# A change to a kernel

A Trainium2 kernel in raw Bass. Each change is traced through the code before it is run; then its result is given, and at the end why.

## The inputs

From the reference program:

~~~python
kernel_name = 'mk_hybrid_d1_jaxref_r8_a1f707'
~~~

The reference program's inputs, by name, type and shape:

~~~text
L0_attn_a_x: float32 [8, 512, 128]
L0_attn_a_Wq: float32 [128, 128]
L0_attn_a_Wk: float32 [128, 128]
L0_attn_a_Wv: float32 [128, 128]
L0_attn_a_g_scale: float32 []
L0_attn_b_Wq: float32 [128, 1024]
L0_attn_b_Wk: float32 [128, 1024]
L0_attn_b_Wv: float32 [128, 1024]
L0_attn_b_Wo: float32 [1024, 128]
L0_attn_b_rel_bias_table: float32 [32, 16]
L0_ffn_w_router: float32 [128, 8]
L0_ffn_w1: float32 [8, 128, 512]
L0_ffn_b1: float32 [8, 512]
L0_ffn_w2: float32 [8, 512, 128]
L0_ffn_b2: float32 [8, 128]
~~~

## The kernel

This version passes the check below. Parts that the changes do not touch are left out, as marked.

~~~python
import math
from contextlib import ExitStack
import numpy as np
import concourse.bass as bass
from concourse import mybir
F32 = mybir.dt.float32
F32R = mybir.dt.float32r
BF16 = mybir.dt.bfloat16
I32 = mybir.dt.int32
ALU = mybir.AluOpType
ACT = mybir.ActivationFunctionType
AX = mybir.AxisListType
P = 128
B, S, D = 8, 512, 128
TB = S // P
NT = B * TB
N_TOK = B * S
HEADS = 16
DA = D // HEADS
VW = 32
DH = 64
PAIRS = HEADS // 2
GROUPS = HEADS // 4
HID = 512
HC = HID // P
E_N, TOPK = 8, 2
# ... lines 27 to 34 left out
REL = 1024
WREL = S + (TB - 1) * P
class Signal:
    BASE = 1
    made = []
    def __init__(self, sem, per, primed=True):
        self.sem, self.per, self.base = sem, per, self.BASE if primed else 0
        if primed:
            Signal.made.append(self)
    def at(self, b, k):
        return self.base + b * self.per + k
# ... lines 46 to 48 left out
def wait(eng, signal, b, k):
    eng.wait_ge(signal.sem, signal.at(b, k))
class Chain:
    def __init__(self, eng, sem):
        self.eng, self.sem, self.n = eng, sem, 0
# ... lines 54 to 89 left out
def setup(nc, g, sem):
# ... lines 91 to 94 left out
    with ExitStack() as mem:
# ... lines 96 to 98 left out
        table = mem.enter_context(nc.sbuf_tensor("bias_table", [BUCKETS, HEADS], F32))
        rows = mem.enter_context(nc.sbuf_tensor("bias_rows", [HEADS, REL], F32))
        rows_ps = mem.enter_context(nc.psum_tensor("bias_rows_ps", [HEADS, REL], F32))
# ... lines 102 to 130 left out
        def _(pe):
            pe.wait_ge(table_in, 32)
            for q in range(2):
                last = nc.tensor.matmul(rows_ps[:, q * 512:q * 512 + 512], table[:, :],
# ... lines 135 to 152 left out
def attention_a(nc, g, sem):
    ctx = ExitStack()
    with ctx:
# ... lines 156 to 163 left out
        xT = sb("xT_a", [D, S])
# ... lines 165 to 188 left out
        o_ps = ps("o_ps", S)
# ... lines 190 to 194 left out
        xT_ready = Signal(sem("xT_ready_a"), 1)
        qk_ps = Signal(sem("qk_ps"), 1)
# ... lines 197 to 199 left out
        v_ready = Signal(sem("v_ready"), GROUPS)
# ... lines 201 to 204 left out
        rest_ready = Signal(sem("rest_ready"), 1)
# ... lines 206 to 209 left out
        NCH = 32
        AT_PE = [3, 7, 11, 17]
        AT_ACT = [5, 9, 13, 20, 23]
        s_ready = Signal(sem("s_ready"), NCH)
        p_ready = Signal(sem("p_ready"), NCH)
        av_done = Signal(sem("av_done"), 8)
# ... lines 216 to 218 left out
        res_done = Signal(sem("res_done_a"), 4)
# ... lines 220 to 222 left out
        def _(sp):
# ... lines 224 to 235 left out
                sp.sem_inc(g["passed_sp"], 1)
            def stacks(grp):
                r, heads = 3 * DA, slice(4 * grp, 4 * grp + 4)
                for m in range(3):
                    sp.dma_start(k_stack[m * r:(m + 1) * r, heads, :],
                                 k_dram[:, :, heads, :].rearrange("n d h t -> (n d) h t")).then_inc(stacks_in[grp].sem, 16)
                    sp.dma_start(q_stack[m * r:(m + 1) * r, heads, :],
                                 q_dram[m:m + 3, :, heads, :].rearrange("n d h t -> (n d) h t")).then_inc(stacks_in[grp].sem, 16)
# ... lines 244 to 246 left out
            with sp.Fori(0, B - 1) as b:
                for grp in range(GROUPS):
                    wait(sp, stacks_in[grp], b, 16 * 6)
                    sp.sem_inc(g["passed_sp"], 1)
                parts_to_dram(b + 1)
                for grp in range(GROUPS):
                    wait(sp, s_ready, b, 8 * grp + 8)
                    stacks(grp)
        @block.gpsimd
        def _(pool):
# ... lines 257 to 263 left out
            def move_v(grp):
                heads = slice(4 * grp, 4 * grp + 4)
                nc.gpsimd.tensor_copy(v_ext[:, :, heads, 0:DA], v_stage[:, :, heads, :]).then_inc(v_ready.sem, 1)
# ... lines 267 to 270 left out
            with pool.Fori(0, B - 1) as b:
                norm_pool(nc, pool, g, ln, lnb, b + 1)
                wait(pool, v_staged, b + 1, 1)
                for grp in range(GROUPS):
                    wait(pool, av_done, b, 2 * grp + 2)
                    pool.sem_inc(g["passed_pool"], 1)
                    move_v(grp)
        @block.scalar
        def _(act):
            act.wait_ge(w_ps, 1)
            nc.scalar.activation(w3[:, :], t_ps[:, 0:3 * D], ACT.Copy).then_inc(w_ready, 1)
            act.wait_ge(gs_step, 2)
            def prepare(b, stage):
                if stage == 0:
                    wait(act, xT_ps, b, 1)
                    nc.scalar.activation(xT[:, :], aux_ps[:, 0:S], ACT.Copy).then_inc(xT_ready.sem, 1)
                elif stage == 1:
                    wait(act, v_ps, b, 1)
                    wait(act, v_ready, 0, b * GROUPS)
                    nc.scalar.activation(v_stage[:, :, :, :],
                                         aux_ps[:, S:2 * S].rearrange("p (t h d) -> p t h d", t=TB, h=HEADS),
                                         ACT.Copy).then_inc(v_staged.sem, 1)
                elif stage == 2:
                    wait(act, qk_ps, b, 1)
                    nc.scalar.activation(squares[:, :], aux_ps[:, :], ACT.Square).then_inc(sq_ready.sem, 1)
                elif stage == 3:
                    wait(act, qkT_ps, b, 1)
                    wait(act, parts_out, 0, b * parts_out.per)
                    nc.scalar.activation(parts[:, 0, :, :], aux_ps[:, :].rearrange("p (n t) -> p n t", n=2),
                                         ACT.Copy).then_inc(hi_ready.sem, 1)
                else:
                    wait(act, rest_ready, b, 1)
                    nc.scalar.activation(parts[:, 1, :, :], rest[:, :].rearrange("p (n t) -> p n t", n=2),
                                         ACT.Copy).then_inc(mid_ready.sem, 1)
            def attend(b, more):
                for c in range(NCH):
                    q = c // 4
                    wait(act, s_ready, b, c + 1)
                    if c % 4 == 0:
                        if q >= 2:
                            wait(act, av_done, b, q - 1)
                        else:
                            wait(act, av_done, 0, b * 8)
# ... lines 314 to 323 left out
        def _(dve):
# ... lines 325 to 328 left out
            def prepare(b, stage):
# ... lines 330 to 332 left out
                elif stage == 1:
# ... lines 334 to 351 left out
                    nc.vector.tensor_tensor(qk_unit[:, :, :].rearrange("p t (n d) -> p (t n) d", d=DA),
                                            aux_ps[:, :].rearrange("p (n d) -> p n d", d=DA),
                                            inv_norms[:, :].unsqueeze(2).to_broadcast([P, TB * 2 * HEADS, DA]),
                                            ALU.mult).then_inc(unit_ready.sem, 1)
                else:
                    wait(dve, hi_ready, b, 1)
                    nc.vector.tensor_tensor(rest[:, :], aux_ps[:, :],
                                            parts[:, 0, :, :].rearrange("p n t -> p (n t)"),
                                            ALU.subtract).then_inc(rest_ready.sem, 1)
# ... lines 361 to 364 left out
            def attend(b, grp):
                wait(dve, av_done, b, 2 * grp + 2)
                nc.vector.tensor_copy(o_sb[:, :], o_ps[:, :]).then_inc(o_copied.sem, 1)
# ... lines 368 to 376 left out
                nc.vector.tensor_tensor(x_part, x_part, o_norm[:, :, :, :].rearrange("p t h d -> p t (h d)"),
                                        ALU.add).then_inc(res_done.sem, 1)
            for stage in range(3):
                prepare(0, stage)
            with dve.Fori(0, B - 1) as b:
# ... lines 382 to 388 left out
            for grp in range(GROUPS):
                attend(B - 1, grp)
        @block.tensor
        def _(pe):
            pe.wait_ge(w_in, 48)
            for n in range(3):
                last = nc.tensor.transpose(t_ps[:, n * P:(n + 1) * P], w_raw[:, n, :], g["ident"][:, :])
            last.then_inc(w_ps, 1)
            pe.wait_ge(w_ready, 1)
            def prepare(b, stage):
                if stage == 0:
                    wait(pe, ln.ready, b, TB)
                    wait(pe, lo_ready, 0, b)
                    for i in range(TB):
                        last = nc.tensor.transpose(aux_ps[:, i * P:(i + 1) * P], xn[:, i, :], g["ident"][:, :])
                    last.then_inc(xT_ps.sem, 1)
                elif stage == 1:
                    wait(pe, xT_ready, b, 1)
                    for i in range(TB):
                        last = nc.tensor.matmul(aux_ps[:, S + i * D:S + (i + 1) * D], xT[:, i * P:(i + 1) * P],
                                                w3[:, 2 * D:3 * D], start=True, stop=True)
                    last.then_inc(v_ps.sem, 1)
                elif stage == 2:
                    wait(pe, v_staged, b, 1)
                    for i in range(TB):
                        last = nc.tensor.matmul(aux_ps[:, i * 2 * D:(i + 1) * 2 * D], xT[:, i * P:(i + 1) * P],
                                                w3[:, 0:2 * D], start=True, stop=True)
                    last.then_inc(qk_ps.sem, 1)
                else:
                    wait(pe, unit_ready, b, 1)
                    for n in range(2):
                        for i in range(TB):
                            last = nc.tensor.transpose(aux_ps[:, n * S + i * P:n * S + (i + 1) * P],
                                                       qk_unit[:, i, n * D:(n + 1) * D], g["ident"][:, :])
                    last.then_inc(qkT_ps.sem, 1)
            def scores(b, c):
                q, hh = c // 4, c % 4
                grp, half = q // 2, q % 2
                head = grp * 4 + hh
                if c % 8 == 0:
                    wait(pe, stacks_in[grp], b, 16 * 6)
                if c >= 2:
                    wait(pe, p_ready, b, c - 1)
                for n in range(2):
                    kt = half * 2 + n
                    last = nc.tensor.matmul(score_ps[c % 2][:, n * S:(n + 1) * S],
                                            k_stack[:, head, kt * P:(kt + 1) * P], q_stack[:, head, :],
                                            start=True, stop=True)
                last.then_inc(s_ready.sem, 1)
            def values(b, q, part):
                grp, half, n = q // 2, q % 2, part // 2
                if part == 0:
                    wait(pe, p_ready, b, 4 * q + 4)
                    if half == 0:
                        wait(pe, v_ready, b, grp + 1)
                        if grp >= 1:
                            wait(pe, o_copied, b, grp)
                for hh in (2 * (part % 2), 2 * (part % 2) + 1):
                    last = nc.tensor.matmul(o_ps[hh * VW:(hh + 1) * VW, :],
                                            v_ext[:, half * 2 + n, grp * 4 + hh, :],
                                            probs[q % 2][:, hh, n * S:(n + 1) * S],
                                            start=(half == 0 and n == 0), stop=(half == 1 and n == 1),
                                            skip_group_check=True)
                if part == 3:
                    last.then_inc(av_done.sem, 1)
            def to_tokens(b, grp):
# ... lines 455 to 459 left out
                for i in range(TB):
                    last = nc.tensor.transpose(t_ps[:, i * P:(i + 1) * P], o_sb[:, i * P:(i + 1) * P],
                                               g["ident"][:, :])
                last.then_inc(oT_ps.sem, 1)
            def attend(b, more):
                for q in range(9):
                    if q >= 3 and q % 2 == 1:
                        to_tokens(b, (q - 3) // 2)
                    for part in range(4):
                        if q < 8:
                            scores(b, 4 * q + part)
                        if q >= 1:
                            values(b, q - 1, part)
                        if more and 4 * q + part in AT_PE:
                            prepare(b + 1, AT_PE.index(4 * q + part))
# ... lines 475 to 477 left out
            with pe.Fori(0, B - 1) as b:
                attend(b, True)
            attend(B - 1, False)
def route(nc, g, sem, f):
    ctx = ExitStack()
    with ctx:
# ... lines 484 to 491 left out
        xT = sb("xT", [D, S])
# ... lines 493 to 499 left out
        before = [wide("before0"), wide("before1")]
# ... lines 501 to 513 left out
        xT_ps, xT_ready = Signal(sem(f"xT_ps_r{f}"), 1), Signal(sem(f"xT_ready_r{f}"), 1)
# ... lines 515 to 527 left out
        def _(act):
            with act.Fori(0, B) as b:
                wait(act, xT_ps, b, 1)
                nc.scalar.activation(xT[:, :], T_ps[:, :], ACT.Copy).then_inc(xT_ready.sem, 1)
                for k in range(TOPK):
                    nc.scalar.activation(rows[k][:, bass.ds(b * TB, TB), 0:D], xn[:, :, :],
                                         ACT.Copy).then_inc(rows_ready.sem, 1)
                wait(act, l_ps, b, 1)
                nc.scalar.activation(logits[:, bass.ds(b * TB, TB), :],
                                     L_ps[:, :].rearrange("p (t e) -> p t e", e=E_N),
                                     ACT.Copy).then_inc(l_ready.sem, 1)
# ... lines 539 to 541 left out
        def _(pe):
            pe.wait_ge(w_in, 16)
            with pe.Fori(0, B) as b:
                wait(pe, ln.ready, b, TB)
                wait(pe, xT_ready, 0, b)
                for i in range(TB):
                    last = nc.tensor.transpose(T_ps[:, i * P:(i + 1) * P], xn[:, i, :], g["ident"][:, :])
                last.then_inc(xT_ps.sem, 1)
                wait(pe, xT_ready, b, 1)
                wait(pe, l_ready, 0, b)
                for i in range(TB):
                    last = nc.tensor.matmul(L_ps[:, i * E_N:(i + 1) * E_N], xT[:, i * P:(i + 1) * P],
                                            w_router[:, :], start=True, stop=True)
                last.then_inc(l_ps.sem, 1)
# ... lines 556 to 558 left out
            nc.tensor.matmul(C_ps[:, :], g["ones"][:, :], before[1][:, :, :].rearrange("p t e -> p (t e)"),
                             start=False, stop=True).then_inc(cnt_ps, 1)
        @block.vector
        def _(dve):
            with dve.Fori(0, B) as b:
# ... lines 564 to 573 left out
            wait(dve, l_ready, 0, B)
# ... lines 575 to 577 left out
            for values, m, oh in ((ex, m1, oh1), (ex2, m2, oh2)):
                ch.link(V.tensor_reduce(m[:, :], values[:, :, :], AX.X, ALU.max))
                ch.link(V.tensor_tensor(eq[:, :, :], values[:, :, :], over_e(m), ALU.is_equal))
# ... lines 581 to 583 left out
                if values is ex:
# ... lines 585 to 587 left out
            ch.step(V.memset(before[0][:, 0:1, :], 0.0))
            ch.link(V.tensor_copy(before[0][:, 1:NT, :], chosen[:, 0:NT - 1, :]))
            src = 0
            for sh in (1, 2, 4, 8, 16):
                a, c = before[src], before[1 - src]
# ... lines 593 to 601 left out
            for k, m in enumerate((m1, m2)):
# ... lines 603 to 605 left out
            for k, oh in enumerate((oh1, oh2)):
# ... lines 607 to 615 left out
        def _(pool):
# ... lines 617 to 622 left out
            with pool.Fori(0, B) as b:
# ... lines 624 to 631 left out
def experts(nc, g, sem, f):
    ctx = ExitStack()
    with ctx:
# ... lines 635 to 638 left out
        two = range(2)
# ... lines 640 to 652 left out
        o_ps = [Signal(sem(f"o_ps{f}{n}"), 1) for n in two]
# ... lines 654 to 661 left out
        def _(sp):
            prime(sp)
            with sp.Fori(0, E_N // 2) as pair:
                for n in two:
# ... lines 666 to 670 left out
                    sp.dma_start(b1[n][:, :], g["b1"].rearrange("e (c p) -> e p c", p=P)[e], allow_slow_non_contiguous=True).then_inc(loaded[n].sem, 16)
                    sp.dma_start(b2[n][:, :], g["b2"][e].unsqueeze(0).to_broadcast([P, D])).then_inc(loaded[n].sem, 16)
        @block.tensor
        def _(pe):
            with pe.Fori(0, E_N // 2) as pair:
                for n in two:
# ... lines 677 to 679 left out
                    for c in range(CT):
                        last = nc.tensor.transpose(T_ps[:, c * P:(c + 1) * P], rows[n][:, c, 0:D], g["ident"][:, :])
                    last.then_inc(rT_ps.sem, 1)
# ... lines 683 to 689 left out
                    for c in range(CT):
                        for m in range(HC):
                            last = nc.tensor.matmul(O_ps[n][:, c * D:(c + 1) * D], hT[:, m, c * P:(c + 1) * P],
                                                    w2[n][:, m, :], start=(m == 0), stop=(m == HC - 1))
                    last.then_inc(o_ps[n].sem, 1)
        @block.scalar
        def _(act):
            with act.Fori(0, E_N // 2) as pair:
                for n in two:
                    e = pair * 2 + n
                    wait(act, rT_ps, e, 1)
                    nc.scalar.activation(rT[:, :], T_ps[:, 0:CAP], ACT.Copy).then_inc(rT_ready.sem, 1)
                    wait(act, o_ps[1 - n], 0, pair + n)
# ... lines 703 to 707 left out
        def _(dve):
            with dve.Fori(0, E_N // 2) as pair:
                for n in two:
                    wait(dve, freed[n], 0, pair)
                    wait(dve, o_ps[n], pair, 1)
# ... lines 713 to 719 left out
        def _(pool):
            for e in range(E_N):
# ... lines 722 to 728 left out
                if e >= 1:
                    pool.wait_ge(sent[1 - n], 16 * CT * ((e + 1) // 2))
                    pool.sem_inc(freed[1 - n].sem, 1)
            pool.wait_ge(sent[1], 16 * CT * (E_N // 2))
def combine(nc, g, sem, f, last):
    with ExitStack() as ctx:
# ... lines 735 to 737 left out
        y_d = g["y_pairs"][f].rearrange("(b t p k) d -> b p t k d", b=B, t=TB, k=TOPK)
        @block.sync
        def _(sp):
            for b in range(B):
# ... lines 742 to 746 left out
        def _(dve):
            for b in range(B):
# ... lines 749 to 754 left out
        def _(act):
            if last:
                for b in range(B):
# ... lines 758 to 760 left out
                act.wait_ge(x_out, 16 * B)
def attention_b(nc, g, sem):
    ctx = ExitStack()
    with ctx:
# ... lines 765 to 768 left out
        two = range(2)
# ... lines 770 to 773 left out
        xT = sb("xT_b", [D, S])
        wq = sb("wq", [D, HEADS * DH])
        wk = sb("wk", [D, HEADS * DH])
        wv = sb("wv", [D, HEADS * DH])
        wo = sb("wo", [P, PAIRS, D])
        bias = sb("bias", [P, HEADS, WREL])
        v = sb("v_b", [P, TB, HEADS * DH])
        q_both = [[sb(f"q_both{n}{s}", [P, S], F32R) for s in two] for n in two]
        k_high = [[sb(f"k_high{n}{s}", [P, S], F32R) for s in two] for n in two]
        k_rest = [[sb(f"k_rest{n}{s}", [P, S], F32R) for s in two] for n in two]
        q_rest = [sb(f"q_rest{n}", [P, S], F32R) for n in two]
# ... lines 785 to 789 left out
        inv = [sb(f"inv{n}", [P, 2, TB]) for n in two]
        inv_row = [sb(f"inv_row{n}", [P, S]) for n in two]
        pT = [sb(f"pT{n}", [P, TB, S]) for n in two]
        ctxT = sb("ctxT", [P, PAIRS, S])
        s_ps = [ps(f"s_ps{n}", S) for n in two]
        p_ps = [ps(f"p_ps{n}", S) for n in two]
        o_ps = ps("o_psb", S)
        q_ps = [ps(f"q_ps{n}", S) for n in two]
        y_ps = ps("y_ps", S)
        w_in, bias_in = sem("wb_in"), sem("bias_in")
# ... lines 800 to 822 stand in the diff
            for dst, name in ((wq, "b_Wq"), (wk, "b_Wk"), (wv, "b_Wv")):
                sp.dma_start(dst[:, :], g[name]).then_inc(w_in, 16)
            sp.dma_start(wo[:, :, :], g["b_Wo"].rearrange("(n p) d -> p n d", p=P)).then_inc(w_in, 16)
            flat = g["bias_skew"].rearrange("h p r -> h (p r)")
            for h in range(HEADS):
                row = flat[h, P - 1:P - 1 + P * (REL - 1)].rearrange("(p r) -> p r", r=REL - 1)[:, 0:WREL]
# ... lines 829 to 851 stand in the diff
            def inverse_rows(b, n):
# ... lines 853 to 859 stand in the diff
                    wait(pool, ctx_ready, b, n - 1)
                else:
# ... lines 862 to 916 stand in the diff
                else:
                    wait(pe, biased_ready, 0, b * NQ)
                q_i = q_both[n % 2][s][:, i * P:(i + 1) * P]
                nc.tensor.matmul(s_ps[c % 2][:, :], q_i, k_high[n % 2][s][:, :], start=True, stop=False)
                nc.tensor.matmul(s_ps[c % 2][:, :], q_i, k_rest[n % 2][s][:, :], start=False, stop=True).then_inc(s_ready.sem, 1)
            def turn(b, h, kt):
                c = h * TB + kt
                if kt == 0:
                    wait(pe, p_ready, b, (h + 1) * TB)
                if c >= 2:
                    wait(pe, pT_ready, b, c - 1)
                else:
                    wait(pe, pT_ready, 0, b * NQ)
                for i in range(TB):
# ... lines 931 to 985 stand in the diff
                wait(act, xT_ps, b, 1)
                nc.scalar.activation(xT[:, :], y_ps[:, :], ACT.Copy).then_inc(xT_ready.sem, 1)
# ... lines 988 to 1009 stand in the diff
                        else:
                            wait(act, inv_ready, 0, b * PAIRS)
                nc.scalar.activation(probs[h % 2][:, i, :], biased[c % 2][:, :], ACT.Exp,
                                     bias=neg_top[h % 2][:, i:i + 1],
                                     accum_out=sums[(h // 2) % 2][:, h % 2, i:i + 1]).then_inc(p_ready.sem, 1)
# ... lines 1015 to 1074 stand in the diff
                    wait(dve, p_ready, b, c - 1)
                else:
                    wait(dve, p_ready, 0, b * NQ)
                wait(dve, s_ready, b, c + 1)
                dve.sem_inc(g["passed"], 1)
                off = (TB - 1 - i) * P
                nc.vector.tensor_tensor_reduce(out=biased[c % 2][:, :], in0=s_ps[c % 2][:, :],
                                               in1=bias[:, h, off:off + S], scale=1.0, scalar=-3.0e38,
                                               op0=ALU.add, op1=ALU.max,
                                               accum_out=top[h % 2][:, i:i + 1]).then_inc(biased_ready.sem, 1)
                wait(dve, biased_ready, b, c + 1)
                nc.vector.tensor_scalar(neg_top[h % 2][:, i:i + 1], top[h % 2][:, i:i + 1], -1.0, None,
                                        ALU.mult).then_inc(neg_ready.sem, 1)
            def invert(b, n):
                wait(dve, p_ready, b, (2 * n + 2) * TB)
                nc.vector.reciprocal(inv[n % 2][:, :, :], sums[n % 2][:, :, :]).then_inc(inv_ready.sem, 1)
            def finish(b, n):
# ... lines 1092 to 1125 stand in the diff
        def sem(name):
            return ctx.enter_context(nc.semaphore(name))
        def sb(name, shape, dt=F32):
            return ctx.enter_context(nc.sbuf_tensor(name, shape, dt))
        g["x_res"] = sb("x_res", [P, NT, D])
        g["ident"] = sb("ident", [P, P])
        g["ones"] = sb("ones_sq", [P, P])
        g["upper"] = sb("upper", [P, P])
        g["neg_half"] = sb("neg_half", [P, 8])
        g["scratch"] = sb("const_flag", [P, 1])
        g["consts_ready"] = sem("consts_ready")
        g["passed"] = sem("passed")
        g["passed_sp"] = sem("passed_sp")
        g["passed_pool"] = sem("passed_pool")
        g["bias_skew"] = nc.dram_tensor("bias_skew", (HEADS, P, REL), F32, kind="Internal").ap()
        g["q_parts"] = nc.dram_tensor("q_parts", (5, DA, HEADS, S), BF16, kind="Internal").ap()
        g["k_parts"] = nc.dram_tensor("k_parts", (3, DA, HEADS, S), BF16, kind="Internal").ap()
        g["inv_rows"] = nc.dram_tensor("inv_rows", (PAIRS, 2, TB, P), F32, kind="Internal").ap()
# ... lines 1144 to 1166 left out
def kernel(**inputs):
# ... lines 1168 to 1180 left out
    g["out"] = nc.dram_tensor("out_0", (B, S, D), F32, kind="ExternalOutput").ap()
# ... lines 1182 to 1184 left out
~~~

## The check

Each version is built for the chip and then run in the instruction-level simulator with its race detector on. The run must end, and the outputs must be finite and agree with the reference within bounds. A version can fail by a data race, a semaphore race, a deadlock, NaN or inf, wrong values, a read of memory that it has not written, or a refusal by the build. The simulator fills memory that was never written with NaN and refuses most reads of bytes that still belong to an earlier tile.

## Change 1, to the kernel above

~~~diff
--- before.py
+++ after.py
@@ -800,23 +800,33 @@
         xT_ps, xT_ready = Signal(sem("xT_ps_b"), 1), Signal(sem("xT_ready_b"), 1)
         v_ps, v_ready = Signal(sem("v_ps_b"), 2 * TB), Signal(sem("v_ready_b"), 2 * TB)
         qk_ps = Signal(sem("qk_ps_b"), 2 * PAIRS)
-        high_ready = Signal(sem("high_ready"), 4 * PAIRS)
-        rest_ready = Signal(sem("rest_ready_b"), 3 * PAIRS)
+        high_ready = Signal(sem("high_ready"), 2 * PAIRS)
+        rest_ready = Signal(sem("rest_ready_b"), 5 * PAIRS)
         halves_in = [Signal(sem(f"halves_in{n}"), 16 * 6 * PAIRS // 2) for n in two]
         NQ = HEADS * TB
         s_ready, biased_ready = Signal(sem("s_ready_b"), NQ), Signal(sem("biased_ready"), NQ)
         neg_ready = Signal(sem("neg_ready"), NQ)
         p_ready = Signal(sem("p_ready_b"), NQ)
         pT_ps, pT_ready = Signal(sem("pT_ps"), NQ), Signal(sem("pT_ready"), NQ)
-        av_done = Signal(sem("av_done_b"), PAIRS)
+        av_done = Signal(sem("av_done_b"), TB * PAIRS)
         inv_ready = Signal(sem("inv_ready"), PAIRS)
         inv_out = Signal(sem("inv_out"), 16 * PAIRS, primed=False)
         inv_in = Signal(sem("inv_in"), 32 * PAIRS, primed=False)
         ctx_ready = Signal(sem("ctx_ready"), PAIRS)
         y_done, res_done = Signal(sem("y_done_b"), 1), Signal(sem("res_done_b"), 1)
         block = ctx.enter_context(nc.Block())
+        def place(b, h, more):
+            if h < 0 or (h >= HEADS and not more):
+                return None
+            return (b, h) if h < HEADS else (b + 1, h - HEADS)
+        def pair_at(b, n, more):
+            if n < 0 or (n >= PAIRS and not more):
+                return None
+            return (b, n) if n < PAIRS else (b + 1, n - PAIRS)
         def other(s):
             return slice((1 - s) * DH, (2 - s) * DH)
+        def own(s):
+            return slice(s * DH, (s + 1) * DH)
         @block.sync
         def _(sp):
             prime(sp)
@@ -829,23 +839,29 @@
                 sp.dma_start(bias[:, h, :], row).then_inc(bias_in, 16)
             def halves(b, n):
                 m = n % 2
-                wait(sp, rest_ready, b, 3 * n + 1)
+                wait(sp, rest_ready, b, 5 * n + 2)
                 sp.sem_inc(g["passed_sp"], 1)
                 for s in two:
-                    own = other(1 - s)
-                    sp.dma_start(q_both[m][s][other(s), :].bitcast(F32), q_rest[m][own, :].bitcast(F32)).then_inc(halves_in[m].sem, 16)
-                wait(sp, rest_ready, b, 3 * n + 3)
+                    sp.dma_start(q_both[m][s][other(s), :].bitcast(F32),
+                                 q_rest[m][own(s), :].bitcast(F32)).then_inc(halves_in[m].sem, 16)
+                wait(sp, rest_ready, b, 5 * n + 3)
                 sp.sem_inc(g["passed_sp"], 1)
                 for s in two:
-                    own = other(1 - s)
-                    for t in (k_high, k_rest):
-                        sp.dma_start(t[m][s][other(s), :].bitcast(F32), t[m][s][own, :].bitcast(F32)).then_inc(halves_in[m].sem, 16)
-            halves(0, 0)
+                    sp.dma_start(k_high[m][s][other(s), :].bitcast(F32),
+                                 k_high[m][s][own(s), :].bitcast(F32)).then_inc(halves_in[m].sem, 16)
+                wait(sp, rest_ready, b, 5 * n + 5)
+                sp.sem_inc(g["passed_sp"], 1)
+                for s in two:
+                    sp.dma_start(k_rest[m][s][other(s), :].bitcast(F32),
+                                 k_rest[m][s][own(s), :].bitcast(F32)).then_inc(halves_in[m].sem, 16)
+            for n in range(3):
+                halves(0, n)
             with sp.Fori(0, B - 1) as b:
-                for n in range(1, PAIRS):
+                for n in range(3, PAIRS):
                     halves(b, n)
-                halves(b + 1, 0)
-            for n in range(1, PAIRS):
+                for n in range(3):
+                    halves(b + 1, n)
+            for n in range(3, PAIRS):
                 halves(B - 1, n)
         @block.gpsimd
         def _(pool):
@@ -853,7 +869,8 @@
                 wait(pool, inv_ready, b, n + 1)
                 pool.sem_inc(g["passed_pool"], 1)
                 row = g["inv_rows"][n]
-                pool.dma_start(row.rearrange("s t p -> p s t"), inv[n % 2][:, :, :], allow_slow_non_contiguous=True).then_inc(inv_out.sem, 16)
+                pool.dma_start(row.rearrange("s t p -> p s t"), inv[n % 2][:, :, :],
+                               allow_slow_non_contiguous=True).then_inc(inv_out.sem, 16)
                 wait(pool, inv_out, b, 16 * (n + 1))
                 pool.sem_inc(g["passed_pool"], 1)
                 if n >= 2:
@@ -862,55 +879,49 @@
                     wait(pool, ctx_ready, 0, b * PAIRS)
                 pool.sem_inc(g["passed_pool"], 1)
                 for s in two:
-                    pool.dma_start(inv_row[n % 2][s * DH:(s + 1) * DH, :],
+                    pool.dma_start(inv_row[n % 2][own(s), :],
                                    row[s].rearrange("t p -> (t p)").unsqueeze(0).to_broadcast([DH, S])).then_inc(inv_in.sem, 16)
             norm_pool(nc, pool, g, ln, lnb, 0)
+            inverse_rows(0, 0)
             with pool.Fori(0, B - 1) as b:
-                for n in range(PAIRS):
+                for n in range(1, PAIRS):
                     inverse_rows(b, n)
-                    if n == 0:
+                    if n == 3:
                         norm_pool(nc, pool, g, ln, lnb, b + 1)
-            for n in range(PAIRS):
+                inverse_rows(b + 1, 0)
+            for n in range(1, PAIRS):
                 inverse_rows(B - 1, n)
         @block.tensor
         def _(pe):
             pe.wait_ge(w_in, 64)
-            def rows_T(b, done):
+            def rows_T(b, first=False):
                 wait(pe, ln.ready, b, TB)
-                wait(pe, res_done, 0, done)
+                if not first:
+                    wait(pe, v_ready, b - 1, 2 * TB)
                 for i in range(TB):
                     last = nc.tensor.transpose(y_ps[:, i * P:(i + 1) * P], xn[:, i, :], g["ident"][:, :])
                 last.then_inc(xT_ps.sem, 1)
-            def make_v(b, m, first=False):
-                if m == 0 and not first:
-                    wait(pe, rest_ready, b - 1, 3 * PAIRS - 2)
-                elif m == 1 and not first:
-                    wait(pe, rest_ready, b - 1, 3 * PAIRS)
-                elif m == TB and not first:
-                    wait(pe, rest_ready, b, 1)
-                elif m == TB + 1 and not first:
-                    wait(pe, rest_ready, b, 3)
-                elif m >= 2:
-                    wait(pe, v_ready, b, m - 1)
+            def make_v(b, m):
+                if m == 0:
+                    wait(pe, xT_ready, b, 1)
+                elif m == TB:
+                    wait(pe, res_done, 0, b)
+                    wait(pe, v_ready, b, m)
+                else:
+                    wait(pe, v_ready, b, m)
                 i, half = m % TB, m // TB
-                nc.tensor.matmul(q_ps[m % 2][:, :], xT[:, i * P:(i + 1) * P], wv[:, half * S:(half + 1) * S],
+                nc.tensor.matmul(y_ps[:, :], xT[:, i * P:(i + 1) * P], wv[:, half * S:(half + 1) * S],
                                  start=True, stop=True).then_inc(v_ps.sem, 1)
-            def project(b, n, first=False):
-                for part, w in enumerate((wq, wk)):
-                    if n == 0 and not first:
-                        wait(pe, v_ready, b, TB - 1 + part)
-                    elif n <= 1:
-                        wait(pe, v_ready, b, 2 * TB - 1 + part)
-                        if n == 1:
-                            wait(pe, rest_ready, b, 1 + 2 * part)
-                    else:
-                        wait(pe, rest_ready, b, 3 * (n - 1) + 1 + 2 * part)
-                    nc.tensor.matmul(q_ps[part][:, :], w[:, n * P:(n + 1) * P], xT[:, :],
-                                     start=True, stop=True).then_inc(qk_ps.sem, 1)
+            def project(b, n, part, first=False):
+                if n >= 1:
+                    wait(pe, rest_ready, b, 5 * (n - 1) + 2 + 3 * part)
+                elif not first:
+                    wait(pe, rest_ready, b - 1, 5 * (PAIRS - 1) + 2 + 3 * part)
+                nc.tensor.matmul(q_ps[part][:, :], (wq, wk)[part][:, n * P:(n + 1) * P], xT[:, :],
+                                 start=True, stop=True).then_inc(qk_ps.sem, 1)
             def scores(b, h, i):
                 n, s, c = h // 2, h % 2, h * TB + i
                 if i == 0 and s == 0:
-                    wait(pe, high_ready, b, 4 * n + 4)
                     wait(pe, halves_in[n % 2], b, 16 * 6 * (n // 2 + 1))
                 if c >= 2:
                     wait(pe, biased_ready, b, c - 1)
@@ -931,55 +942,69 @@
                     last = nc.tensor.transpose(p_ps[c % 2][:, i * P:(i + 1) * P],
                                                probs[h % 2][:, i, kt * P:(kt + 1) * P], g["ident"][:, :])
                 last.then_inc(pT_ps.sem, 1)
-            def values(b, n):
-                wait(pe, pT_ready, b, (2 * n + 2) * TB)
-                if n >= 1:
-                    wait(pe, ctx_ready, b, n)
-                for kt in range(TB):
-                    for s in two:
-                        h = 2 * n + s
-                        last = nc.tensor.matmul(o_ps[s * DH:(s + 1) * DH, :], v[:, kt, h * DH:(h + 1) * DH],
-                                                pT[s][:, kt, :], start=(kt == 0), stop=(kt == TB - 1),
-                                                skip_group_check=True)
+            def values(b, n, kt):
+                if kt == 0:
+                    if n >= 1:
+                        wait(pe, ctx_ready, b, n)
+                    else:
+                        wait(pe, ctx_ready, 0, b * PAIRS)
+                wait(pe, pT_ready, b, (2 * n + 1) * TB + kt + 1)
+                if n % (PAIRS // 2) == 0 and kt == 0:
+                    wait(pe, v_ready, b, TB if n == 0 else 2 * TB)
+                for s in two:
+                    h = 2 * n + s
+                    last = nc.tensor.matmul(o_ps[s * DH:(s + 1) * DH, :], v[:, kt, h * DH:(h + 1) * DH],
+                                            pT[s][:, kt, :], start=(kt == 0), stop=(kt == TB - 1),
+                                            skip_group_check=True)
                 last.then_inc(av_done.sem, 1)
-            def batch(b, more):
-                for h in range(HEADS + 1):
+            def output(b, j, more):
+                if j == 0:
+                    wait(pe, ctx_ready, b, PAIRS)
+                    if more:
+                        wait(pe, v_ready, b + 1, TB)
+                    else:
+                        wait(pe, v_ready, b, 2 * TB)
+                i = j // 2
+                for n in range(PAIRS // 2 * (j % 2), PAIRS // 2 * (j % 2 + 1)):
+                    last = nc.tensor.matmul(y_ps[:, i * D:(i + 1) * D], ctxT[:, n, i * P:(i + 1) * P], wo[:, n, :],
+                                            start=(n == 0), stop=(n == PAIRS - 1))
+                if j == 2 * TB - 1:
+                    last.then_inc(y_done.sem, 1)
+            v_first = {(12, 1): 0, (12, 3): 1, (13, 1): 2, (14, 1): 3}
+            v_second = {(5, 1): 4, (5, 3): 5, (6, 1): 6, (6, 3): 7}
+            def stream(b, heads, more):
+                for h in heads:
                     for i in range(TB):
-                        if h < HEADS:
-                            scores(b, h, i)
-                        if i == 0 and h % 2 == 1 and h >= 3:
-                            values(b, (h - 3) // 2)
-                        if h >= 1:
-                            turn(b, h - 1, i)
-                        if i == 1 and h % 2 == 0:
-                            if h // 2 + 1 < PAIRS:
-                                project(b, h // 2 + 1)
-                            elif h == HEADS - 2 and more:
-                                project(b + 1, 0)
-                        if i == 3 and h == 12 and more:
-                            rows_T(b + 1, b)
-                        if h == 13 and more:
-                            if i == 0:
-                                wait(pe, xT_ready, b + 1, 1)
-                            make_v(b + 1, i)
-                values(b, PAIRS - 1)
-                if more:
-                    for m in range(TB, 2 * TB):
-                        make_v(b + 1, m)
-                wait(pe, ctx_ready, b, PAIRS)
-                for i in range(TB):
-                    for n in range(PAIRS):
-                        last = nc.tensor.matmul(y_ps[:, i * D:(i + 1) * D], ctxT[:, n, i * P:(i + 1) * P], wo[:, n, :],
-                                                start=(n == 0), stop=(n == PAIRS - 1))
-                last.then_inc(y_done.sem, 1)
-            rows_T(0, 0)
-            wait(pe, xT_ready, 0, 1)
-            for m in range(2 * TB):
-                make_v(0, m, first=True)
-            project(0, 0, first=True)
+                        at = place(b, h, more)
+                        if at:
+                            scores(*at, i)
+                        at = place(b, h - 1, more)
+                        if at:
+                            turn(*at, i)
+                        at = pair_at(b, (h - 2) // 2 if i >= 2 and h % 2 == 0 else (h - 3) // 2 if i < 2 and h % 2 == 1 else -1, more)
+                        if at:
+                            values(*at, (i + 2) % TB)
+                        at = pair_at(b, (h + 3) // 2, more)
+                        if at and h % 2 == 1 and i >= 2:
+                            project(*at, i - 2)
+                        if (h, i) == (11, 3) and more:
+                            rows_T(b + 1)
+                        if (h, i) in v_first and more:
+                            make_v(b + 1, v_first[h, i])
+                        if (h, i) in v_second:
+                            make_v(b, v_second[h, i])
+                        if h >= HEADS + 2:
+                            output(b, (h - HEADS - 2) * TB + i, more)
+            rows_T(0, first=True)
+            for m in range(TB):
+                make_v(0, m)
+            for n in two:
+                for part in two:
+                    project(0, n, part, first=True)
+            stream(0, range(4), True)
             with pe.Fori(0, B - 1) as b:
-                batch(b, True)
-            batch(B - 1, False)
+                stream(b, range(4, HEADS + 4), True)
+            stream(B - 1, range(4, HEADS + 4), False)
         @block.scalar
         def _(act):
             def copy_xT(b):
@@ -988,22 +1013,24 @@
             def copy_v(b, m):
                 wait(act, v_ps, b, m + 1)
                 i, half = m % TB, m // TB
-                nc.scalar.activation(v[:, i, half * S:(half + 1) * S], q_ps[m % 2][:, :], ACT.Copy).then_inc(v_ready.sem, 1)
-            def high(b, n, before):
-                wait(act, s_ready, *before)
-                wait(act, qk_ps, b, 2 * n + 1)
-                for s in two:
-                    nc.scalar.activation(q_both[n % 2][s][:, :], q_ps[0][:, :], ACT.Copy,
+                nc.scalar.activation(v[:, i, half * S:(half + 1) * S], y_ps[:, :], ACT.Copy).then_inc(v_ready.sem, 1)
+            def high(b, n, part, first=False):
+                if part == 0 and n >= 1 or not first:
+                    wait(act, s_ready, b, (2 * n - 2) * TB)
+                wait(act, qk_ps, b, 2 * n + part + 1)
+                if part == 0:
+                    nc.scalar.activation(q_both[n % 2][0][:, :], q_ps[0][:, :], ACT.Copy,
                                          scale=1.0 / math.sqrt(DH)).then_inc(high_ready.sem, 1)
-                wait(act, qk_ps, b, 2 * n + 2)
-                for s in two:
-                    nc.scalar.activation(k_high[n % 2][s][:, :], q_ps[1][:, :], ACT.Copy).then_inc(high_ready.sem, 1)
+                else:
+                    nc.scalar.activation(k_high[n % 2][0][:, :], q_ps[1][:, :], ACT.Copy).then_inc(high_ready.sem, 1)
             def exps(b, h, i):
                 c = h * TB + i
                 wait(act, neg_ready, b, c + 1)
                 if i == 0:
                     if h >= 2:
                         wait(act, pT_ps, b, (h - 1) * TB)
+                    else:
+                        wait(act, pT_ps, 0, b * NQ - (1 - h) * TB if h == 1 else b * NQ)
                     if h % 2 == 0:
                         if h >= 4:
                             wait(act, inv_ready, b, h // 2 - 1)
@@ -1015,60 +1042,68 @@
             def copy_pT(b, h, kt):
                 c = h * TB + kt
                 wait(act, pT_ps, b, c + 1)
-                if kt == 0:
+                if h % 2 == 0:
                     if h >= 2:
-                        wait(act, av_done, b, h // 2)
-                    else:
-                        wait(act, av_done, 0, b * PAIRS)
+                        wait(act, av_done, b, TB * (h // 2 - 1) + kt + 1)
+                    elif kt == 0:
+                        wait(act, av_done, 0, b * PAIRS * TB)
                 nc.scalar.activation(pT[h % 2][:, kt, :], p_ps[c % 2][:, :], ACT.Copy).then_inc(pT_ready.sem, 1)
-            def batch(b, more):
-                for h in range(HEADS + 1):
+            v_first = {(12, 2): 0, (13, 0): 1, (13, 2): 2, (14, 2): 3}
+            v_second = {(5, 2): 4, (6, 0): 5, (6, 2): 6, (7, 0): 7}
+            def stream(b, heads, more):
+                for h in heads:
                     for i in range(TB):
-                        if h < HEADS:
-                            exps(b, h, i)
-                        if h >= 1:
-                            copy_pT(b, h - 1, i)
-                        if i == 2 and h % 2 == 0:
-                            n = h // 2 + 1
-                            if n < PAIRS:
-                                high(b, n, (b, (2 * n - 2) * TB) if n >= 2 else (0, b * NQ))
-                            elif h == HEADS - 2 and more:
-                                high(b + 1, 0, (b, 14 * TB))
-                        if h == 13 and more:
-                            if i == 0:
-                                copy_xT(b + 1)
-                                wait(act, av_done, b, PAIRS // 2)
-                            else:
-                                copy_v(b + 1, i - 1)
-                            if i == 3:
-                                copy_v(b + 1, 3)
-                if more:
-                    wait(act, av_done, b, PAIRS)
-                    for m in range(TB, 2 * TB):
-                        copy_v(b + 1, m)
+                        at = pair_at(b, (h + 2) // 2, more)
+                        if at and h % 2 == 0 and i == 0:
+                            high(*at, 0)
+                        now = place(b, h, more)
+                        if now:
+                            exps(*now, i)
+                        if at and h % 2 == 0 and i == 0:
+                            high(*at, 1)
+                        now = place(b, h - 1, more)
+                        if now:
+                            copy_pT(*now, i)
+                        if (h, i) == (12, 0) and more:
+                            copy_xT(b + 1)
+                        if (h, i) in v_first and more:
+                            if v_first[h, i] == 0:
+                                wait(act, av_done, b, TB * PAIRS // 2)
+                            copy_v(b + 1, v_first[h, i])
+                        if (h, i) in v_second:
+                            copy_v(b, v_second[h, i])
             copy_xT(0)
-            for m in range(2 * TB):
+            for m in range(TB):
                 copy_v(0, m)
-            high(0, 0, (0, 0))
+            for part in two:
+                high(0, 0, part, first=True)
+            stream(0, range(4), True)
             with act.Fori(0, B - 1) as b:
-                batch(b, True)
-            batch(B - 1, False)
+                stream(b, range(4, HEADS + 4), True)
+            stream(B - 1, range(4, HEADS + 4), False)
         @block.vector
         def _(dve):
             dve.wait_ge(bias_in, 16 * HEADS)
             def norm(b):
                 norm_vector(nc, dve, g, ln, lnb, b, lambda i: xn[:, i, :], lambda: wait(dve, xT_ps, 0, b))
-            def rests(b, n, before):
+            def rest_q(b, n):
                 m = n % 2
-                wait(dve, high_ready, b, 4 * n + 2)
-                wait(dve, halves_in[m], *before)
+                wait(dve, high_ready, b, 2 * n + 1)
+                wait(dve, halves_in[m], b, 16 * 6 * (n // 2))
+                nc.vector.tensor_copy(q_both[m][1][:, :], q_both[m][0][:, :]).then_inc(rest_ready.sem, 1)
                 nc.vector.scalar_tensor_tensor(out=q_rest[m][:, :], in0=q_ps[0][:, :], scalar=1.0 / math.sqrt(DH),
                                                in1=q_both[m][0][:, :].bitcast(F32), op0=ALU.mult,
                                                op1=ALU.subtract).then_inc(rest_ready.sem, 1)
-                wait(dve, high_ready, b, 4 * n + 4)
-                for s in two:
-                    nc.vector.tensor_tensor(k_rest[m][s][:, :], q_ps[1][:, :], k_high[m][s][:, :].bitcast(F32),
+            def rest_k(b, n, j):
+                m = n % 2
+                if j == 0:
+                    wait(dve, high_ready, b, 2 * n + 2)
+                    nc.vector.tensor_copy(k_high[m][1][:, :], k_high[m][0][:, :]).then_inc(rest_ready.sem, 1)
+                elif j == 1:
+                    nc.vector.tensor_tensor(k_rest[m][0][:, :], q_ps[1][:, :], k_high[m][0][:, :].bitcast(F32),
                                             ALU.subtract).then_inc(rest_ready.sem, 1)
+                else:
+                    nc.vector.tensor_copy(k_rest[m][1][:, :], k_rest[m][0][:, :]).then_inc(rest_ready.sem, 1)
             def largest(b, h, i):
                 c = h * TB + i
                 if c >= 2:
@@ -1092,34 +1127,42 @@
                 wait(dve, inv_in, b, 32 * (n + 1))
                 if n == 0:
                     wait(dve, y_done, 0, b)
-                wait(dve, av_done, b, n + 1)
+                wait(dve, av_done, b, TB * (n + 1))
                 nc.vector.tensor_tensor(ctxT[:, n, :], o_ps[:, :], inv_row[n % 2][:, :], ALU.mult).then_inc(ctx_ready.sem, 1)
-            def batch(b, more):
-                for h in range(HEADS):
-                    for i in range(TB):
-                        largest(b, h, i)
-                        if i == 0 and h % 2 == 0 and h >= 2:
-                            invert(b, h // 2 - 1)
-                        if i == 1 and h % 2 == 1 and h >= 3:
-                            finish(b, (h - 3) // 2)
-                        if i == 3 and h % 2 == 0:
-                            n = h // 2 + 1
-                            if n < PAIRS:
-                                rests(b, n, (b, 16 * 6 * ((n - 2) // 2 + 1)) if n >= 2 else (0, b * halves_in[1].per))
-                            elif h == HEADS - 2 and more:
-                                rests(b + 1, 0, (b, halves_in[0].per))
-                    if h == 3 and more:
-                        norm(b + 1)
-                invert(b, PAIRS - 1)
-                finish(b, PAIRS - 1)
+            def residual(b):
                 wait(dve, y_done, b, 1)
                 x_b = x_res[:, bass.ds(b * TB, TB), :]
                 nc.vector.tensor_tensor(x_b, x_b, y_ps[:, :].rearrange("p (t d) -> p t d", d=D), ALU.add).then_inc(res_done.sem, 1)
+            def stream(b, heads, more):
+                for h in heads:
+                    for i in range(TB):
+                        at = place(b, h, more)
+                        if at:
+                            largest(*at, i)
+                        at = pair_at(b, (h + 2) // 2, more)
+                        if at and h % 2 == 0:
+                            if i == 0:
+                                rest_q(*at)
+                            else:
+                                rest_k(*at, i - 1)
+                        at = pair_at(b, (h - 2) // 2, more)
+                        if at and h % 2 == 0 and i == 0:
+                            invert(*at)
+                        if (h, i) == (HEADS + 3, 3):
+                            residual(b)
+                        at = pair_at(b, (h - 3) // 2, more)
+                        if at and h % 2 == 1 and i == 3:
+                            finish(*at)
+                        if (h, i) == (8, 3) and more:
+                            norm(b + 1)
             norm(0)
-            rests(0, 0, (0, 0))
+            rest_q(0, 0)
+            for j in range(3):
+                rest_k(0, 0, j)
+            stream(0, range(4), True)
             with dve.Fori(0, B - 1) as b:
-                batch(b, True)
-            batch(B - 1, False)
+                stream(b, range(4, HEADS + 4), True)
+            stream(B - 1, range(4, HEADS + 4), False)
 def build(nc, g):
     ctx = ExitStack()
     with ctx:
~~~

### Trace

1. The diff, hunk by hunk.
   - Signals: `high_ready` goes to 2 per pair, `rest_ready` to 5, `av_done` to TB*PAIRS. The helpers `place`, `pair_at` and `own` are added.
   - sync `halves`: three waits at 5n+2, 5n+3 and 5n+5, over `q_both`, `k_high`, `k_rest` and `q_rest`. The first three pairs are peeled.
   - gpsimd: `inverse_rows` is peeled by one, and `norm_pool` moves to n == 3.
   - tensor: `make_v` now writes `y_ps`. `project` is per part, `values` per kt, `output` is split into 8, and `stream` runs heads 4..19.
   - scalar: `copy_v` reads `y_ps`, `high` writes only s = 0, and `exps` gains a `pT_ps` wait for h < 2. `copy_pT` waits per kt.
   - vector: `rest_q` (2 increments) and `rest_k` (3 increments over j = 0, 1, 2), `residual`, `stream`.

2. Space and build. No SBUF or PSUM tensor is added. The one-bank tiles are `s_ps` x2, `p_ps` x2, `o_ps`, `q_ps` x2 and `y_ps`, 8 banks of 2 KiB as before. The new `tensor_copy` calls go from F32R SBUF to F32R SBUF on VectorE, 128 partitions, and `scalar_tensor_tensor` keeps its operands. `[P, S]` in `y_ps` from `make_v` is 512 fp32, exactly one bank. No refusal shows.

3. Prologue, to see which operations are reached. PE runs `rows_T(0, first=True)`, then `make_v(0, 0)` waits `xT_ready` and `make_v(0, 1)` waits `v_ready` 1. ACT runs `copy_xT(0)` and `copy_v(0, 0..3)`. PE then projects (0,0,0) and (0,0,1) without waits, into `q_ps`. ACT `high(0, 0, part, first=True)`: `part == 0 and n >= 1 or not first` is False for both parts, so it waits only `qk_ps` 1 and 2. DVE `rest_q(0, 0)` waits `high_ready` 1 and `halves_in[0]` 0. All of this proceeds, and DVE reaches `rest_k(0, 0, j)`.

4. Numbering of `rest_ready` for pair n: 5n+1 is the copy to `q_both[m][1]`, 5n+2 is `q_rest`, 5n+3 is the copy to `k_high[m][1]`. Then 5n+4 is the subtraction into `k_rest[m][0]`, and 5n+5 is the copy to `k_rest[m][1]`. Query half: can the DMA overwrite `q_both[m][0][64:128]` before DVE has read it? Its readers are 5n+1 and 5n+2, and sync waits `rest_ready, b, 5 * n + 2`. That line closes it.

5. Key half: the same question for `k_high[m][0]`. After `wait(sp, rest_ready, b, 5 * n + 3)`, sync issues for s = 0 `k_high[m][s][other(s), :]` from `own(s)`. That writes partitions 64..127 of `k_high[m][0]`. The readers of those partitions are
   - 5n+3, `tensor_copy(k_high[m][1][:, :], k_high[m][0][:, :])`, which is waited for;
   - 5n+4, `tensor_tensor(k_rest[m][0][:, :], q_ps[1][:, :], k_high[m][0][:, :].bitcast(F32), ALU.subtract)`, over all 128 partitions, which is not.

   With n = 0: base 1, the wait is at 1+3 = 4, and the subtraction raises the count to 5 only when done. Could another wait on sync cover it? Only the later `5 * n + 5` does, and it stands after the `k_high` DMAs. Could DVE be made to finish first? `rest_k` j = 1 has no wait and feeds none that sync takes before the DMA. The read and the DMA write of the same bytes are therefore unordered. The removed code waited `3 * n + 3`, after both subtractions.

6. In the steady loop it is wider: for h even, j = 0 runs at i = 1 and j = 1 at i = 2, with `largest` between them and its waits on `s_ready` and `p_ready`. The DMA can land in between. `k_rest[m][0][64:128]` would then be `q_ps[1]` minus the other head's high part, and `k_rest[m][1]` copies it, its own half included. The race has a numerical consequence as well.

7. Same-engine hazard in the prologue: `for j in range(3): rest_k(0, 0, j)`. j = 1 writes `k_rest[0][0]`, and j = 2 reads it as the next DVE instruction with no wait. The Trainium skill's VectorE page, on the DRAIN, says it does not make a same-engine read after write safe and that the tail is seen stale. So this is a second unordered pair, also in the prologue. In the loop, `largest` stands between with `wait(dve, biased_ready, b, c + 1)`, which also covers j = 1, since DVE completes in order.

8. PSUM `q_ps[1]`: `project(b, n, 1)` waits `5 * (n - 1) + 5`, after both readers of the part (the ACT copy and the subtraction). `q_ps[0]` waits `5 * (n - 1) + 2`, likewise after both. Closed.

9. `y_ps`: `make_v(b, m)` for m >= 1 waits `v_ready, b, m`, the preceding evacuation. `make_v(b, 4)` also waits `res_done, 0, b`. `output` at j = 0 waits `v_ready` of b+1 at TB, so the four first-half copies are out. Closed.

10. `exps` for h = 0 of the next batch. The line is `b * NQ - (1 - h) * TB if h == 1 else b * NQ`. For h = 1 it gives b*NQ, and for h = 0 also b*NQ. Stream head 16, i = 0 in the first Fori trip (b = 0) calls `exps(1, 0, 0)`, which waits `pT_ps` 64 beyond the base, all turns of batch 0. Is that reachable?
    - PE `turn(0, 15, 2)` has c = 62 and waits `pT_ready, b, 61`.
    - Increment 61 is `copy_pT(0, 15, 0)`.
    - ACT issues that copy in `stream` at (16, 0) after `exps`.

    So ACT waits for turn 64, PE waits for copy 61, and copy 61 stands behind ACT's wait. That is a cycle. ACT and PE queues run in order, so the batch boundary hangs on every schedule.

11. Order of the two. The cycle is met at the end of batch 0, head 16. The unordered `k_high` access is met in the prologue, before `stream(0, range(4), True)`: DVE issues j = 1 directly after j = 0, and sync issues the DMA on j = 0's increment. Nothing in steps 2 and 3 blocks either.

12. Weighing. The deadlock of step 10 is certain but late. The missing order of step 5 exists for every pair on every schedule, starting with pair 0, and step 7 adds a second one in the same place. With the race detector on, the forecast is a data race over `k_high[0][0][64:128]` (or `k_rest[0][0]`), ahead of the hang.

Verdict before the run: it fails with a data race (chance of passing: 2 in 100).

### Result

The version failed with a data race.

~~~text
RaceCondition: Single-core race (core 0)
READ(k_rest00) without proper synchronization with prior op WRITE(k_rest00) which is DVE instruction #563, but this READ is only synchronized with DVE instructions through #559.
Prior Instruction I-5652 : DVE TensorTensor out=[dt.float32r@k_rest00_set:[[512, 128], [1, 512]]] in=[dt.float32@q_ps1_set:[[512, 128], [1, 512]], dt.float32@k_high00_set:[[512, 128], [1, 512]]] op=AluOpType.subtract  update:S[rest_ready_b]++1
Current Instruction I-5653 : DVE TensorCopy out=[dt.float32r@k_rest01_set:[[512, 128], [1, 512]]] in=[dt.float32r@k_rest00_set:[[512, 128], [1, 512]]]  update:S[rest_ready_b]++1
~~~

## Trying a fix

Step 7 found it: instruction I-5652 is the `k_rest00` subtraction, DVE #563, and I-5653 is the copy into `k_rest01`, synchronized only through #559. The repair adds the missing `rest_ready` wait and also mends what steps 5 and 10 found.

~~~diff
--- before.py
+++ after.py
@@ -845,5 +845,5 @@
                     sp.dma_start(q_both[m][s][other(s), :].bitcast(F32),
                                  q_rest[m][own(s), :].bitcast(F32)).then_inc(halves_in[m].sem, 16)
-                wait(sp, rest_ready, b, 5 * n + 3)
+                wait(sp, rest_ready, b, 5 * n + 4)
                 sp.sem_inc(g["passed_sp"], 1)
                 for s in two:
@@ -1030,6 +1030,4 @@
                     if h >= 2:
                         wait(act, pT_ps, b, (h - 1) * TB)
-                    else:
-                        wait(act, pT_ps, 0, b * NQ - (1 - h) * TB if h == 1 else b * NQ)
                     if h % 2 == 0:
                         if h >= 4:
@@ -1104,4 +1102,5 @@
                                             ALU.subtract).then_inc(rest_ready.sem, 1)
                 else:
+                    wait(dve, rest_ready, b, 5 * n + 4)
                     nc.vector.tensor_copy(k_rest[m][1][:, :], k_rest[m][0][:, :]).then_inc(rest_ready.sem, 1)
             def largest(b, h, i):
~~~

Count 5n+4 is the subtraction's own increment, so it orders both the `k_rest` copy and the `k_high` DMAs after it. For h < 2 the removed `pT_ps` wait is replaced by ACT's order: `copy_pT` of head h-2 at kt 3 has already waited for the last reader of `probs`. No count changes. The remaining risk is a fault further on in the stream, or in the left-out `norm_vector` and `norm_pool`. Chance of passing: 82 in 100.

The patched version passed the check.

The run confirms that the three edits together pass; it tests none alone, and the patched version was not run on a chip. VectorE's added wait at 5n+4 cures the reported fault. In the loop it repeats order that `largest` already gives. Sync now starts the `k_high` DMAs one `rest_ready` count later, after the subtraction that reads `k_high[m][0]`; in the loop, instructions of `largest` stand between the two counts. The try's "No count changes" holds for the increments alone, since the count that sync waits for rises by one. The removed `pT_ps` wait was redundant for h = 1. For h = 0 it asked for four turns more than the readers of `probs[0]` need, which closed the cycle of step 10; ACT's earlier `copy_pT` waits cover what is needed. The check called for no further edit.

## Why change 1 failed

The deciding rule is the one that step 7 takes from the Trainium skill's VectorE page: the DRAIN does not make a same-engine read-after-write safe. Before the change each `k_rest[m][s]` was computed on its own, as `q_ps[1]` minus `k_high[m][s]`, so no VectorE instruction read `k_rest`. A chip is given no order here either. The stale copy that the page measured read only the tail of a tile, while this one reads the whole tile, so stale columns in `k_rest[0][1]` are a risk and not a shown result. This kernel on a chip: not run.

The trace in hindsight. Step 7 decided it: it names the very pair and the VectorE rule, and shows why `largest` covers the loop.

Step 12 puts `k_high[0][0][64:128]` first and `k_rest[0][0]` only in brackets. The detector stopped at the latter, though both stand in the prologue.

Recounting bears out steps 5 and 10. The sync wait at 5n+3 came before the subtraction at 5n+4, and the patched version waits at 5n+4. In step 10 the wait of `exps` for h = 0 asked for all 64 turns, although the last earlier reader of `probs[0]` is head 14, whose turns end at 60. ACT has already waited for that count in `copy_pT(0, 14, 3)`, so the patched version drops the wait. The first run stopped before either fault was reported, and no run tested either alone.

To carry over. Where a VectorE instruction reads what an earlier VectorE instruction wrote, look for a wait or an explicit drain between them; the wait may be on the producer's increment or on that of a later VectorE compute instruction. A rewrite that turns independent writes into a compute step and a copy of its result creates such a pair; check it in the peeled prologue too. The loop may hide the gap behind another instruction's wait.
